# A change to a kernel

A Trainium2 kernel in raw Bass. Each change is traced through the code before it is run; then its result is given, and at the end why.

## The inputs

From the reference program:

~~~python
kernel_name = 'mk_seq_preln_d2_jaxref_r4_984b71'
~~~

The reference program's inputs, by name, type and shape:

~~~text
L0_attn_x: float32 [8, 1024, 256]
L0_attn_gamma1: float32 [256]
L0_attn_beta1: float32 [256]
L0_attn_wq: float32 [256, 16, 16]
L0_attn_wk: float32 [256, 16, 16]
L0_attn_wv: float32 [256, 16, 16]
L0_attn_wo: float32 [16, 16, 256]
L0_attn_w1: float32 [256, 1024]
L0_attn_b1: float32 [1024]
L0_attn_w2: float32 [1024, 256]
L0_attn_b2: float32 [256]
L0_ffn_Win: float32 [256, 64]
L0_ffn_bin_: float32 [64]
L0_ffn_W1: float32 [64, 16]
L0_ffn_b1: float32 [64, 16]
L0_ffn_W2: float32 [64, 16]
L0_ffn_b2: float32 [64]
L0_ffn_Wout: float32 [64, 256]
L0_ffn_bout: float32 [256]
L1_attn_Wq: float32 [256, 256]
L1_attn_bq: float32 [256]
L1_attn_Wl: float32 [256, 64]
L1_attn_bl: float32 [64]
L1_attn_Wk: float32 [64, 256]
L1_attn_bk: float32 [256]
L1_attn_Wv: float32 [64, 256]
L1_attn_bv: float32 [256]
L1_attn_Wo: float32 [256, 256]
L1_attn_bo: float32 [256]
L1_ffn_Wg: float32 [8, 256, 256]
L1_ffn_Wu: float32 [8, 256, 256]
L1_ffn_Wd: float32 [8, 256, 256]
L1_ffn_Wr: float32 [256, 8]
L1_ffn_temperature: float32 [1]
~~~

## The kernel

This version passes the check below. Parts that the changes do not touch are left out, as marked.

~~~python
# ... lines 1 to 4 stand in the diff
ALU = mybir.AluOpType
ACT = mybir.ActivationFunctionType
F32 = mybir.dt.float32
F16 = mybir.dt.float16
AX_X = mybir.AxisListType.X
P = 128
BATCH, TOKENS, D = 8, 1024, 256
TT = TOKENS // P
NB = 512
IB = TOKENS // NB
KC = D // P
HEADS, DH = 16, 16
# ... lines 17 to 20 left out
LATENT = 64
EXPERTS, EI = 8, 256
ET = EI // P
# ... lines 24 to 35 stand in the diff
SCALE = DH ** -0.5
ZONE_CENTER = 1.0 / math.e
ZONE_LOWER = 0.5 - math.log(4.0 / 3.0)
ZONE_UPPER = 0.5
class Signal:
    def __init__(self, sem, per_batch, at_start=0):
        self.sem, self.per_batch, self.at_start = sem, per_batch, at_start
    def at(self, b, n):
        return b * self.per_batch + self.at_start + n
def build(nc, a, out):
    nc.disable_value_cache = True
    ctx = ExitStack()
    with ctx:
        def sb(name, shape, dt=F32):
            return ctx.enter_context(nc.sbuf_tensor(name, shape, dt))
        def signal(name, per_batch=1, at_start=0):
            return Signal(ctx.enter_context(nc.semaphore(name)), per_batch, at_start)
        def split_weight(name, shape):
            return sb(name + "_hi", shape, F16), sb(name + "_lo", shape, F16)
# ... lines 55 to 59 left out
        wq1 = split_weight("wq1", [P, KC, D])
        wk1 = split_weight("wk1", [LATENT, D])
# ... lines 62 to 78 left out
        bq = sb("bq", [P, KC])
        bk = sb("bk", [P, KC])
        bl = sb("bl", [LATENT, 1])
# ... lines 82 to 87 left out
        ident16 = sb("ident16", [P, P], F16)
        head_mask = sb("head_mask", [P, 2, P])
        ones_tok = sb("ones_tok", [P, P])
        before = sb("before", [P, EXPERTS, EXPERTS])
        eps = sb("eps", [P, 2, TT // 2])
        neg_half = sb("neg_half", [P, TT // 2])
        x_tok = sb("x_tok", [P, TT, D])
        r0 = sb("r0", [P, 2 * TT * D])
# ... lines 96 to 112 stand in the diff
            return region[:, start:start + size].rearrange(pattern, **kw)
        y_tok = view(r0, 0, TT * D, "p (t d) -> p t d", d=D)
        n_tok = view(r0, TT * D, TT * D, "p (t d) -> p t d", d=D)
        probs = view(r0, 0, P_SLOTS * NB, "p (s n) -> p s n", n=NB)
        kv_tok = view(r1, 0, TT * 2 * D, "p (t n) -> p t n", n=2 * D)
        v_aug = view(r1, 0, TT * HEADS * 32, "p (t h c) -> p t h c", h=HEADS, c=32)
        h_ff = view(r2, 0, FT * NB, "p (f n) -> p f n", n=NB)
        attT0 = view(r2, 0, KC * TOKENS, "p (c n) -> p c n", c=KC)
        den0 = view(r2, 2048, 2 * NB, "p (s n) -> p s n", n=NB)
        gtmp = view(r2, 3072, 2 * NB, "p (s n) -> p s n", n=NB)
# ... lines 123 to 143 stand in the diff
        hi_split = signal("hi_split")
        lo_split = signal("lo_split")
        setup_step = signal("setup_step")
# ... lines 147 to 185 left out
        k1_full = signal("k1_full", 4)
        k1_hi_done = signal("k1_hi_done", 4)
        k1_lo_done = signal("k1_lo_done", 4)
        q1_full = signal("q1_full", 4)
        q1_hi_done = signal("q1_hi_done", 4)
        q1_lo_done = signal("q1_lo_done", 4)
# ... lines 192 to 211 stand in the diff
        route_step = signal("route_step", ROUTE_STEPS)
        route_exp = signal("route_exp", 3)
        gate_full = signal("gate_full", EXPERTS * 4)
# ... lines 215 to 218 left out
        moe_done = signal("moe_done", EXPERTS * TT, at_start=1)
        stored = signal("stored", 64, at_start=1)
        def stage(region, start, rows, shape):
            n = math.prod(shape)
            names = "abc"[:len(shape)]
            v = region[0:rows, start:start + n]
# ... lines 225 to 229 left out
        st_kv = stage(r3, 2048, P, [KC, 2 * D])
# ... lines 231 to 260 left out
        plain_loads = [
# ... lines 262 to 267 left out
            (b1[:], column(dr["L0_attn_b1"], P)), (bq[:], column(dr["L1_attn_bq"], P)),
            (bk[:], column(dr["L1_attn_bk"], P)), (bl[:], column(dr["L1_attn_bl"], LATENT)),
# ... lines 270 to 272 left out
        for s in range(2):
            rows = slice(s * M0, (s + 1) * M0)
            plain_loads += [
                (bin2[rows, :], column(dr["L0_ffn_bin_"], M0)),
                (w1p[rows, :], halves(w1p, dr["L0_ffn_W1"])[s]), (b1p[rows, :], halves(b1p, dr["L0_ffn_b1"])[s]),
                (w2p[rows, :], halves(w2p, dr["L0_ffn_W2"])[s]),
            ]
        zeroed_loads = [(wo1[32 * c:32 * c + DH, :, :],
                         dr["L1_attn_Wo"].rearrange("(g c r) n -> c r g n", g=GROUPS, c=GH)[c])
                        for c in range(GH)]
        zeroed_loads.append((wo1[DH:DH + 1, 0, :], dr["L1_attn_bo"].rearrange("(a n) -> a n", a=1)))
        zeroed_loads.append((b2p[0:M0, :], column(dr["L0_ffn_b2"], M0)))
        N_LOADS = sum(len(x[0]) for x in split_plan) + len(plain_loads) + len(zeroed_loads)
# ... lines 286 to 291 stand in the diff
            for loads, _, _ in split_plan:
                for dst, src in loads:
                    sp.dma_start(dst, src).then_inc(weights_loaded.sem, 16)
            with nc.allow_non_contiguous_dma(reason="a few KB of per-partition vectors, once"):
                for dst, src in plain_loads:
                    sp.dma_start(dst, src).then_inc(weights_loaded.sem, 16)
            sp.wait_ge(setup_step.sem, 2)
            with nc.allow_non_contiguous_dma(reason="one of them is a per-partition vector"):
# ... lines 300 to 320 stand in the diff
                      .then_inc(stored.sem, 16)
            sp.wait_ge(stored.sem, BATCH * stored.per_batch + stored.at_start)
        @block.gpsimd
        def _(pool):
            pool.memset(wo1[:], 0.0).then_inc(setup_step.sem, 1)
            pool.memset(b2p[:], 0.0).then_inc(setup_step.sem, 1)
# ... lines 327 to 339 stand in the diff
                               pattern=[[-1, EXPERTS], [1, EXPERTS]], channel_multiplier=0)\
                .then_inc(setup_step.sem, 1)
            mask = head_mask[:].rearrange("p a (h d) -> p a h d", d=DH)
# ... lines 343 to 354 stand in the diff
                for s in range(2):
                    half = slice(s * TT // 2, (s + 1) * TT // 2)
                    pool.wait_ge(stats_done.sem, stats_done.at(b, norm * TT + (s + 1) * TT // 2))
                    pool.tensor_tensor(var_eps[:, half], mv[:, half, 1], eps[:, which_eps, :], ALU.add)\
                        .then_inc(eps_added.sem, 1)
                    pool.wait_ge(eps_added.sem, eps_added.at(b, norm * 2 + s + 1))
                    pool.tensor_tensor(rstd[:, half], var_eps[:, half], neg_half[:], ALU.pow)\
                        .then_inc(rstd_done.sem, 1)
            with pool.Fori(0, BATCH) as b:
                pool.wait_ge(moe_done.sem, moe_done.at(b, 0))
                for s in range(2):
                    half = slice(s * TT // 2, (s + 1) * TT // 2)
                    pool.dma_start(x_tok[:, half, :], x_view[b, :, half, :]).then_inc(x_loaded.sem, 16)
# ... lines 368 to 372 left out
                pool.memset(v_aug[:, :, :, DH:32], 1.0).then_inc(v_ones_done.sem, 1)
                rstds(b, 3, 0)
                pool.wait_ge(norm_done.sem, norm_done.at(b, 4 * TT))
                pool.tensor_tensor(x_tok[:], x_tok[:], bout_all[:].unsqueeze(1).to_broadcast([P, TT, D]),
# ... lines 377 to 380 left out
        def _(act):
            act.wait_ge(weights_loaded.sem, 16 * N_LOADS)
            for _, staged, (hi, _) in split_plan:
                act.activation(hi[:], staged, ACT.Copy).then_inc(hi_split.sem, 1)
            def xT_his(b, n, affine):
                for k in range(4):
# ... lines 387 to 392 left out
                    else:
                        act.activation(dst, bank[XT_BANK[n] + k][:], ACT.Copy).then_inc(xT_hi_done.sem, 1)
            with act.Fori(0, BATCH) as b:
                xT_his(b, 0, True)
                xT_his(b, 1, True)
                for i in range(IB):
                    for f in range(FT):
# ... lines 400 to 403 left out
                        act.activation(h_ff[:, f, :], bank[4 + f % 4][:], ACT.Gelu, bias=b1[:, f:f + 1])\
# ... lines 405 to 411 left out
                for i in range(IB):
                    act.wait_ge(s_full.sem, s_full.at(b, i + 1))
                    act.activation(s_dup[:, i * NB:(i + 1) * NB], bank[4 + i][:], ACT.Identity, bias=bin2[:])\
                        .then_inc(s_done.sem, 1)
                act.wait_ge(s_done.sem, s_done.at(b, 2))
                for k in range(PAIRS):
                    if k >= 2:
                        act.wait_ge(g_done.sem, g_done.at(b, k - 1))
                    act.activation(relu_s[:, k % 2, :], s_dup, ACT.Relu, bias=b1p[:, k:k + 1],
                                   scale=w1p[:, k:k + 1]).then_inc(relu_done.sem, 1)
                xT_his(b, 3, False)
                for i in range(IB):
# ... lines 424 to 465 stand in the diff
                act.wait_ge(route_step.sem, route_step.at(b, ROUTE_DIST))
                act.activation(rt[:, 6], rt[:, 5], ACT.Exp, scale=-1.0 / 0.1).then_inc(route_exp.sem, 1)
                act.activation(rt[:, 7], rt[:, 5], ACT.Exp, scale=-1.0 / 0.3).then_inc(route_exp.sem, 1)
# ... lines 469 to 475 left out
        def _(pe):
            pe.wait_ge(lo_split.sem, N_SPLIT)
            pe.wait_ge(consts_made.sem, 1)
            def split_product(out_ap, stationary, moving):
                chunks = stationary[1]
                terms = [(c, ps, pm) for c in range(chunks) for ps, pm in ((0, 0), (1, 0), (0, 1))]
                for k, (c, ps, pm) in enumerate(terms):
                    last = pe.matmul(out_ap, stationary[0](ps, c), moving(pm, c),
                                     start=(k == 0), stop=(k == len(terms) - 1))
                return last
# ... lines 486 to 493 left out
            def cols(w, lo, hi):
                return (lambda part, c: w[part][:, c, lo:hi], KC)
            def x_cols(lo, hi):
                return lambda part, c: xT[part][:, c, lo:hi]
            with pe.Fori(0, BATCH) as b:
                transposes(b, 1, 0)
                for t in range(TT):
# ... lines 501 to 503 left out
                    split_product(bank[4 + t % 4][:],
                                  (lambda part, c: xT[part][:, c, t * P:(t + 1) * P], KC),
                                  lambda part, c: wkv0[part][:, c, :]).then_inc(kv_full.sem, 1)
                for k in range(4):
                    m, i = divmod(k, IB)
                    split_product(bank[k][:], cols(wq0, m * P, (m + 1) * P),
                                  x_cols(i * NB, (i + 1) * NB)).then_inc(q_full.sem, 1)
# ... lines 511 to 539 left out
                for i in range(IB):
                    pe.wait_ge(xT_lo_done.sem, xT_lo_done.at(b, 8))
                    for f in range(FT):
# ... lines 543 to 545 left out
                        split_product(bank[4 + f % 4][:], cols(w1, f * P, (f + 1) * P),
                                      x_cols(i * NB, (i + 1) * NB)).then_inc(h_full.sem, 1)
# ... lines 548 to 557 left out
                for i in range(IB):
                    pe.wait_ge(xT_lo_done.sem, xT_lo_done.at(b, 8 + 2 * (i + 1)))
                    split_product(bank[4 + i][:], cols(win, 0, 2 * M0),
                                  x_cols(i * NB, (i + 1) * NB)).then_inc(s_full.sem, 1)
# ... lines 562 to 570 left out
                for i in range(IB):
                    pe.wait_ge(xT_lo_done.sem, xT_lo_done.at(b, 12 + 2 * (i + 1)))
# ... lines 573 to 586 stand in the diff
                        at = (2 * tp + t) * P
                        last = split_product(bank[4 + tp][:, t * D:(t + 1) * D],
                                             (lambda part, c: latT[part][:, at:at + P], 1),
                                             lambda part, c: wv1[part][:])
                    last.then_inc(v1_full.sem, 1)
                pe.wait_ge(q1_lo_done.sem, q1_lo_done.at(b, 4))
# ... lines 593 to 657 stand in the diff
                            at = (2 * tp + t) * P
                            last = pe.matmul(bank[tp][:, t * D:(t + 1) * D], oT[:, g, at:at + P], wo1[:, g, :],
                                             start=(g == 0), stop=(g == GROUPS - 1))
# ... lines 661 to 663 left out
                for t in range(TT):
                    pe.wait_ge(xT_lo_done.sem, xT_lo_done.at(b, 16 + 2 * (t // 4 + 1)))
                    last = split_product(bank[0][:, t * EXPERTS:(t + 1) * EXPERTS],
                                         (lambda part, c: xT[part][:, c, t * P:(t + 1) * P], KC),
                                         lambda part, c: wr[part][:, c, :])
                last.then_inc(route_full.sem, 1)
                def gate_up(e):
                    for k in range(4):
                        m, i = divmod(k, IB)
# ... lines 673 to 675 left out
                        for w, at, sig in ((wg, 4, gate_full), (wu, 5, up_full)):
                            split_product(bank[at + 2 * (j % 2)][:],
                                          (lambda part, c: w[part][:, e, c, m * P:(m + 1) * P], KC),
                                          x_cols(i * NB, (i + 1) * NB)).then_inc(sig.sem, 1)
# ... lines 680 to 699 left out
        def _(dve):
            dve.wait_ge(consts_made.sem, 1)
            for k, (_, staged, (hi, lo)) in enumerate(split_plan):
                dve.wait_ge(hi_split.sem, k + 1)
# ... lines 704 to 712 stand in the diff
                for s in range(2):
                    half = range(s * TT // 2, (s + 1) * TT // 2)
                    for t in half:
                        dve.wait_ge(ready.sem, ready.at(b, math.ceil((t + 1) * per_tile)))
                        dve.bn_stats(bn[:, t, :], src[:, t, :]).then_inc(bn_done.sem, 1)
                    dve.wait_ge(bn_done.sem, bn_done.at(b, n * TT + half[-1] + 1))
                    carry_wait()
                    for t in half:
                        dve.bn_aggr(mv[:, t, :], bn[:, t, :]).then_inc(stats_done.sem, 1)
                for t in range(TT):
                    if t % 4 == 0:
                        dve.wait_ge(rstd_done.sem, rstd_done.at(b, n * 2 + t // 4 + 1))
                    dve.tensor_scalar(dst[:, t, :], src[:, t, :], mv[:, t, 0:1], rstd[:, t:t + 1],
                                      ALU.subtract, ALU.mult).then_inc(norm_done.sem, 1)
            def xT_los(b, n, affine):
                for k in range(4):
                    i, c = divmod(k, KC)
                    src = bank[XT_BANK[n] + k][:]
                    at = slice(i * NB, (i + 1) * NB)
                    dve.wait_ge(xT_hi_done.sem, xT_hi_done.at(b, 4 * n + k + 1))
                    if affine:
                        if k >= 2:
                            dve.wait_ge(xT_lo_done.sem, xT_lo_done.at(b, 4 * n + k - 1))
                        dve.tensor_scalar(gtmp[:, k % 2, :], src, gamma[:, c:c + 1], beta[:, c:c + 1],
                                          ALU.mult, ALU.add).then_inc(xT_affine.sem, 1)
# ... lines 738 to 741 left out
            with dve.Fori(0, BATCH) as b:
# ... lines 743 to 756 left out
                for m in range(KC):
                    dve.wait_ge(kvs_full.sem, kvs_full.at(b, m + 1))
                    dve.tensor_tensor(kvsB[:, m], bank[4 + m][:, 0:2 * P].rearrange("p (a n) -> p a n", a=2),
                                      head_mask[:], ALU.mult).then_inc(kvs_done.sem, 1)
                for k in range(4):
# ... lines 762 to 767 left out
                    dve.tensor_tensor(attT0[:, m, i * NB:(i + 1) * NB], bank[2 * (k % 2)][:],
                                      den0[:, k % 2, :], ALU.mult).then_inc(att0_done.sem, 1)
# ... lines 770 to 782 left out
                for n in range(4):
                    pair = slice(2 * n, 2 * n + 2)
# ... lines 785 to 789 left out
                for k in range(PAIRS):
                    dve.wait_ge(relu_done.sem, relu_done.at(b, k + 1))
                    if k == 0:
                        dve.tensor_scalar(g_acc, relu_s[:, 0, :], w2p[:, 0:1], b2p[:], ALU.mult, ALU.add)\
# ... lines 794 to 796 left out
                    dve.scalar_tensor_tensor(out=g_acc, in0=relu_s[:, k % 2, :], scalar=w2p[:, k:k + 1],
                                             in1=g_acc, op0=ALU.mult, op1=ALU.add).then_inc(g_done.sem, 1)
                dve.wait_ge(x_bout_done.sem, x_bout_done.at(b, 1))
                for tp in range(4):
                    pair = slice(2 * tp, 2 * tp + 2)
                    dve.wait_ge(fo_full.sem, fo_full.at(b, tp + 1))
                    dve.tensor_tensor(x_tok[:, pair, :], bank[tp][:].rearrange("p (t d) -> p t d", d=D),
                                      x_tok[:, pair, :], ALU.add).then_inc(x2_done.sem, 1)
                norm(b, 4, x_tok, n_tok, x2_done, 0.5)
                xT_los(b, 3, False)
                for i in range(IB):
                    at = slice(i * NB, (i + 1) * NB)
                    dve.wait_ge(lat_hi_done.sem, lat_hi_done.at(b, i + 1))
# ... lines 810 to 819 stand in the diff
                                                 in1=hi[:, m, at], op0=ALU.add, op1=ALU.subtract)\
                           .then_inc(lo_done.sem, 1)
                for tp in range(4):
                    dve.wait_ge(v1_full.sem, v1_full.at(b, tp + 1))
                    dve.tensor_tensor(v_aug[:, 2 * tp:2 * tp + 2, :, 0:DH],
# ... lines 825 to 871 stand in the diff
                    dve.tensor_tensor(x_tok[:, pair, :], bank[tp][:].rearrange("p (t d) -> p t d", d=D),
                                      x_tok[:, pair, :], ALU.add).then_inc(x3_done.sem, 1)
# ... lines 874 to 881 left out
                def per_expert(v):
                    return v.unsqueeze(2).to_broadcast([P, TT, EXPERTS])
# ... lines 884 to 886 left out
                step(dve.tensor_scalar(z, bank[0][:, 0:TT * EXPERTS].rearrange("p (t e) -> p t e", e=EXPERTS),
                                       rtemp[:], None, ALU.mult))
# ... lines 889 to 928 left out
                def hidden(e):
                    for k in range(4):
# ... lines 931 to 934 left out
                        dve.tensor_tensor(h_moe[:, e % 2, m, i * NB:(i + 1) * NB], silu[:, j % 2, :],
                                          bank[5 + 2 * (j % 2)][:], ALU.mult).then_inc(hmoe_done.sem, 1)
                def weigh(e):
                    for t in range(TT):
# ... lines 939 to 942 left out
                        dve.scalar_tensor_tensor(out=moe_acc[:, t, :], in0=bank[t // 2][:, (t % 2) * D:(t % 2 + 1) * D],
                                                 scalar=route_w[:, t, e:e + 1],
                                                 in1=(moe_acc if e else x_tok)[:, t, :],
                                                 op0=ALU.mult, op1=ALU.add).then_inc(moe_done.sem, 1)
# ... lines 947 to 975 left out
~~~

## The check

Each version is built for the chip and then run in the instruction-level simulator with its race detector on. The run must end, and the outputs must be finite and agree with the reference within bounds. A version can fail by a data race, a semaphore race, a deadlock, NaN or inf, wrong values, a read of memory that it has not written, or a refusal by the build. The simulator fills memory that was never written with NaN and refuses most reads of bytes that still belong to an earlier tile. The race detector takes semaphore waits and drains, with what follows from them, as order. Queue order serves between TensorE's matmuls and transposes, except in the row-tile case below; on another engine it does not order a compute instruction's write after an earlier compute instruction's read, whatever the distance. It also counts as data races, when nothing orders them, two engines on one PSUM bank and 32-partition quadrant, reads included; two matmuls from different row tiles of one tiling mode into one bank and quadrant; and two Pool instructions in which different Q7 cores both read or both write the same 16 partitions, the cores being counted from each operand's start partition. A wait on an engine's compute instruction covers its earlier compute instructions. Most reads of SBUF or PSUM bytes last written under another tensor's name are refused, padding included.

## Change 1, to the kernel above

~~~diff
--- before.py
+++ after.py
@@ -1,4 +1,5 @@
 import math
+import struct
 from contextlib import ExitStack
 import concourse.bass as bass
 from concourse import mybir
@@ -24,12 +25,12 @@
 GROUPS, GH = 4, 4
 HALF = 64
 SPLIT_ROWS = 3 * DH
-STACK_ROWS = SPLIT_ROWS + 2
 MAX_UNIT = 256.0
+PAIR_OF_UNITS = 0x5C005C00
+UNITS = GROUPS * IB
 P_SLOTS = 8
-BURST = GH
-BURSTS = TT * IB
-MAX_TILES = TT * GH * IB
+BURSTS = TT
+MAX_TILES = (TT // IB) * GH * IB
 AHEAD = MAX_TILES + 12
 NORMS = 6
 ROUTE_STEPS = 28
@@ -96,17 +97,20 @@
         r1 = sb("r1", [P, 4096])
         r2 = sb("r2", [P, 4096])
         r3 = sb("r3", [P, 4096])
-        xT = (sb("xT_hi", [P, KC, TOKENS], F16), sb("xT_lo", [P, KC, TOKENS], F16))
+        xT_both = sb("xT", [P, 2, KC, TOKENS], F16)
+        xT = (xT_both[:, 0], xT_both[:, 1])
         qs = sb("q_stack", [P, 2, GH, TOKENS], F16)
         ks = sb("k_stack", [P, 2, GH, TOKENS], F16)
         bn = sb("bn", [P, TT, 6])
         mv = sb("mv", [P, TT, 2])
         var_eps = sb("var_eps", [P, TT])
         rstd = sb("rstd", [P, TT])
-        row_max = sb("row_max", [P, 2, TT, GH, IB])
-        head_max = sb("head_max", [P, TT, GH])
-        m16 = sb("m16", [P, TT, GH, 2], F16)
-        mT = sb("mT", [2 * GH, TOKENS], F16)
+        row_max = sb("row_max", [P, 2, TT // IB, GH, IB])
+        head_max = sb("head_max", [P, TT // IB, GH])
+        m16 = sb("m16", [P, TT // IB, GH, 2], F16)
+        mT = sb("mT", [2 * GH, NB], F16)
+        max_rows = sb("max_rows", [P, GH])
+        zero_cell = sb("zero_cell", [P, 1])
         rt = sb("route", [P, 12, TT, EXPERTS])
         rt1 = sb("route_sums", [P, 6, TT])
         def view(region, start, size, pattern, **kw):
@@ -123,21 +127,23 @@
         s_dup = r2[:, 0:TOKENS]
         relu_s = view(r2, 1024, 2 * TOKENS, "p (s n) -> p s n", s=2)
         g_acc = r2[:, 3072:4096]
-        qkT = [r2[:, 1024 * k:1024 * (k + 1)].bitcast(F16).rearrange("p (c n) -> p c n", c=KC)
-               for k in range(4)]
-        qT_hi, qT_lo, kT_hi, kT_lo = qkT
-        den1 = view(r2, 0, 2 * TOKENS, "p (s n) -> p s n", s=2)
+        qT_hi, qT_lo, kT_hi, kT_lo = [r3[:, 1024 * k:1024 * (k + 1)].bitcast(F16)
+                                      .rearrange("p (c n) -> p c n", c=KC) for k in range(4)]
+        latT = [r2[0:LATENT, 512 * k:512 * (k + 1)].bitcast(F16) for k in range(2)]
+        den1 = view(r2, 0, 2 * NB, "p (s n) -> p s n", s=2)
+        late_words = {2: xT_both[:].bitcast(F32).rearrange("p a c n -> p (a c n)"), 3: r2[:, 2048:4096]}
+        k_stack = [ks[:, 0], ks[:, 1]] + [late_words[g].bitcast(F16).rearrange("p (h n) -> p h n", h=GH)
+                                          for g in (2, 3)]
         h_moe = view(r2, 0, 2 * ET * TOKENS, "p (s m n) -> p s m n", s=2, m=ET)
         qpT = view(r3, 0, KC * TOKENS, "p (c n) -> p c n", c=KC)
         t1 = view(r3, 0, TT * D, "p (t d) -> p t d", d=D)
         add1 = view(r3, 2048, TT * D, "p (t d) -> p t d", d=D)
-        latT = [r3[0:LATENT, 512 * k:512 * (k + 1)].bitcast(F16) for k in range(2)]
         oT = view(r3, 0, GROUPS * TOKENS, "p (g n) -> p g n", g=GROUPS)
         moe_acc = view(r3, 0, TT * D, "p (t d) -> p t d", d=D)
         silu = view(r3, 2048, 2 * NB, "p (s n) -> p s n", n=NB)
         pairs = [view(r3, 3072 + 512 * k, 512, "p (t e f) -> p t e f", e=EXPERTS, f=EXPERTS)
                  for k in range(2)]
-        wait_cell = sb("wait_cell", [P, 3])
+        wait_cell = sb("wait_cell", [P, 4])
         kvsB = view(r3, 2048, KC * 2 * P, "p (c a n) -> p c a n", c=KC, a=2)
         bank = [ctx.enter_context(nc.psum_tensor(f"bank{k}", [P, NB], F32)) for k in range(8)]
         weights_loaded = signal("weights_loaded")
@@ -192,20 +198,23 @@
         v1_full = signal("v1_full", 4)
         v1_done = signal("v1_done", 4)
         v_ones_done = signal("v_ones_done", 1)
-        stack_loaded = [signal(f"stack_loaded{s}", 16 * 6 * GH) for s in range(2)]
-        rows_full = signal("rows_full", GROUPS * MAX_TILES)
-        rows_max_done = signal("rows_max_done", GROUPS * MAX_TILES)
-        max_step = signal("max_step", 2 * GROUPS)
-        m16_done = signal("m16_done", GROUPS)
-        mT_full = signal("mT_full", GROUPS)
-        mT_done = signal("mT_done", GROUPS)
-        m_loaded = signal("m_loaded", 16 * GH * GROUPS)
-        cols_full = signal("cols_full", GROUPS * BURSTS * BURST)
-        exp_done = signal("exp_done", GROUPS * BURSTS * BURST)
-        av_done = signal("av_done", GROUPS * BURSTS)
-        o_done = signal("o_done", 2 * GROUPS)
-        den_step = signal("den_step", 2 * GROUPS)
-        att1_done = signal("att1_done", GROUPS)
+        late_slots_ready = signal("late_slots_ready", 4)
+        q_loaded = [signal(f"q_loaded{slot}", 16 * 2 * 3 * GH) for slot in range(2)]
+        k_loaded = [signal(f"k_loaded{g}", 16 * 3 * GH) for g in range(GROUPS)]
+        rows_full = signal("rows_full", UNITS * MAX_TILES)
+        rows_max_done = signal("rows_max_done", UNITS * MAX_TILES)
+        max_step = signal("max_step", 2 * UNITS)
+        m16_done = signal("m16_done", UNITS)
+        mT_full = signal("mT_full", UNITS)
+        mT_done = signal("mT_done", UNITS)
+        m_loaded = signal("m_loaded", 16 * UNITS)
+        m_cleared = signal("m_cleared", 16 * GROUPS, at_start=1)
+        cols_full = signal("cols_full", UNITS * BURSTS * GH)
+        exp_done = signal("exp_done", UNITS * BURSTS * GH)
+        av_done = signal("av_done", UNITS * BURSTS)
+        o_done = signal("o_done", UNITS)
+        den_step = signal("den_step", 2 * UNITS)
+        att1_done = signal("att1_done", UNITS)
         o1_full = signal("o1_full", 4)
         x3_done = signal("x3_done", 4)
         route_full = signal("route_full", 1)
@@ -286,6 +295,26 @@
         N_SPLIT = len(split_plan)
         x_view = dr["L0_attn_x"].rearrange("b (t p) d -> b p t d", p=P)
         out_view = out.rearrange("b (t p) d -> b p t d", p=P)
+        def stack_rows(g, hh, part):
+            row, at = HALF * (g % 2) + DH * hh, HALF * (g // 2) + DH * part
+            return slice(row, row + DH), slice(at, at + DH)
+        def load_q(eng, g):
+            for hh in range(GH):
+                for part in range(3):
+                    rows, at = stack_rows(g, hh, part)
+                    eng.dma_start(qs[at, g % 2, hh, :], (qT_hi, qT_lo, qT_hi)[part][rows, g // 2, :])\
+                       .then_inc(q_loaded[g % 2].sem, 16)
+        def load_k(eng, g):
+            for hh in range(GH):
+                for part in range(3):
+                    rows, at = stack_rows(g, hh, part)
+                    eng.dma_start(k_stack[g][at, hh, :], (kT_hi, kT_hi, kT_lo)[part][rows, g // 2, :])\
+                       .then_inc(k_loaded[g].sem, 16)
+        def load_maxima(eng, u):
+            g, ib = divmod(u, IB)
+            at = HALF * (g // 2) + SPLIT_ROWS
+            eng.dma_start(qs[at:at + 2 * GH, g % 2, :, ib * NB:(ib + 1) * NB],
+                          mT[:].unsqueeze(1).to_broadcast([2 * GH, GH, NB])).then_inc(m_loaded.sem, 16)
         block = ctx.enter_context(nc.Block())
         @block.sync
         def _(sp):
@@ -300,21 +329,26 @@
                 for dst, src in zeroed_loads:
                     sp.dma_start(dst, src).then_inc(weights_loaded.sem, 16)
             with sp.Fori(0, BATCH) as b:
+                sp.wait_ge(m_cleared.sem, m_cleared.at(b, 0))
+                sp.wait_ge(k1_lo_done.sem, k1_lo_done.at(b, 2))
+                load_k(sp, 0)
+                sp.wait_ge(q1_lo_done.sem, q1_lo_done.at(b, 2))
+                load_q(sp, 1)
                 sp.wait_ge(q1_lo_done.sem, q1_lo_done.at(b, 4))
+                load_q(sp, 3)
+                load_k(sp, 1)
                 sp.wait_ge(k1_lo_done.sem, k1_lo_done.at(b, 4))
-                for s in range(2):
-                    for hh in range(GH):
-                        rows = slice(HALF * s + DH * hh, HALF * s + DH * (hh + 1))
-                        for part, (q_src, k_src) in enumerate(((qT_hi, kT_hi), (qT_lo, kT_hi), (qT_hi, kT_lo))):
-                            at = slice(HALF * s + DH * part, HALF * s + DH * (part + 1))
-                            sp.dma_start(qs[at, :, hh, :], q_src[rows, :, :]).then_inc(stack_loaded[s].sem, 16)
-                            sp.dma_start(ks[at, :, hh, :], k_src[rows, :, :]).then_inc(stack_loaded[s].sem, 16)
+                sp.wait_ge(late_slots_ready.sem, late_slots_ready.at(b, 4))
+                load_k(sp, 2)
+                load_k(sp, 3)
+                for u in range(1, UNITS):
+                    sp.wait_ge(mT_done.sem, mT_done.at(b, u + 1))
+                    load_maxima(sp, u)
+                sp.wait_ge(exp_done.sem, exp_done.at(b, UNITS * BURSTS * GH))
                 for g in range(GROUPS):
-                    sp.wait_ge(mT_done.sem, mT_done.at(b, g + 1))
-                    for hh in range(GH):
-                        at = HALF * (g % 2) + SPLIT_ROWS
-                        sp.dma_start(qs[at:at + 2, g // 2, hh, :], mT[2 * hh:2 * hh + 2, :])\
-                          .then_inc(m_loaded.sem, 16)
+                    at = HALF * (g // 2) + SPLIT_ROWS
+                    sp.dma_start(qs[at:at + 2 * GH, g % 2], qs[at + 2 * GH:at + 4 * GH, g % 2])\
+                      .then_inc(m_cleared.sem, 16)
                 for tp in range(4):
                     sp.wait_ge(moe_done.sem, moe_done.at(b, (EXPERTS - 1) * TT + 2 * tp + 2))
                     sp.dma_start(out_view[b, :, 2 * tp:2 * tp + 2, :], moe_acc[:, 2 * tp:2 * tp + 2, :])\
@@ -327,13 +361,29 @@
             pool.memset(ident[:], 0.0).then_inc(setup_step.sem, 1)
             pool.memset(head_mask[:], 1.0).then_inc(setup_step.sem, 1)
             pool.memset(before[:], 0.0).then_inc(setup_step.sem, 1)
-            pool.memset(ks[:], MAX_UNIT).then_inc(setup_step.sem, 1)
+            pool.memset(ks[:], 0.0).then_inc(setup_step.sem, 1)
             pool.memset(qs[:], 0.0).then_inc(setup_step.sem, 1)
             pool.memset(ones_tok[:], 1.0).then_inc(setup_step.sem, 1)
             pool.memset(eps[:, 0, :], 1e-5).then_inc(setup_step.sem, 1)
             pool.memset(eps[:, 1, :], 1e-6).then_inc(setup_step.sem, 1)
             pool.memset(neg_half[:], -0.5).then_inc(setup_step.sem, 1)
-            pool.wait_ge(setup_step.sem, 11)
+            pool.memset(zero_cell[:], 0.0).then_inc(setup_step.sem, 1)
+            pair = float(struct.unpack("f", struct.pack("I", PAIR_OF_UNITS))[0])
+            pool.memset(max_rows[:], pair).then_inc(setup_step.sem, 1)
+            pool.wait_ge(setup_step.sem, 13)
+            for s in range(2):
+                half = max_rows[HALF * s:HALF * (s + 1), :]
+                pool.affine_select(out=half, in_=half, compare_op=ALU.is_ge, fill=0.0, base=-SPLIT_ROWS,
+                                   pattern=[[-2, GH]], channel_multiplier=1).then_inc(setup_step.sem, 1)
+            pool.wait_ge(setup_step.sem, 15)
+            for s in range(2):
+                half = max_rows[HALF * s:HALF * (s + 1), :]
+                pool.affine_select(out=half, in_=half, compare_op=ALU.is_ge, fill=0.0, base=SPLIT_ROWS + 1,
+                                   pattern=[[2, GH]], channel_multiplier=-1).then_inc(setup_step.sem, 1)
+            pool.wait_ge(setup_step.sem, 17)
+            for slot in range(2):
+                pool.tensor_copy(ks[0:HALF, slot].bitcast(F32), max_rows[0:HALF, :].unsqueeze(2)
+                                 .to_broadcast([HALF, GH, TOKENS // 2])).then_inc(setup_step.sem, 1)
             pool.affine_select(out=ident[:], in_=ident[:], compare_op=ALU.not_equal, fill=1.0, base=0,
                                pattern=[[-1, P]], channel_multiplier=1).then_inc(setup_step.sem, 1)
             pool.affine_select(out=before[:], in_=before[:], compare_op=ALU.is_ge, fill=1.0, base=0,
@@ -343,12 +393,12 @@
             pool.affine_select(out=mask, in_=mask, compare_op=ALU.is_ge, fill=0.0, base=0,
                                pattern=[[0, 2], [-DH, P // DH], [0, DH]], channel_multiplier=1)\
                 .then_inc(setup_step.sem, 1)
-            pool.wait_ge(setup_step.sem, 14)
+            pool.wait_ge(setup_step.sem, 22)
             pool.affine_select(out=mask, in_=mask, compare_op=ALU.is_ge, fill=0.0, base=DH - 1,
                                pattern=[[0, 2], [DH, P // DH], [0, DH]], channel_multiplier=-1)\
                 .then_inc(setup_step.sem, 1)
             pool.tensor_copy(ident16[:], ident[:]).then_inc(setup_step.sem, 1)
-            pool.wait_ge(setup_step.sem, 16)
+            pool.wait_ge(setup_step.sem, 24)
             pool.wait_ge(weights_loaded.sem, 16 * N_LOADS)
             pool.memset(eps[:, 0, :], 1e-5).then_inc(consts_made.sem, 1)
             def rstds(b, norm, which_eps):
@@ -424,42 +474,62 @@
                     act.wait_ge(lat_full.sem, lat_full.at(b, i + 1))
                     act.activation(latT[0][:, i * NB:(i + 1) * NB], bank[i][0:LATENT, :], ACT.Identity,
                                    bias=bl[:]).then_inc(lat_hi_done.sem, 1)
-                for k in range(4):
-                    m, i = divmod(k, IB)
-                    act.wait_ge(k1_full.sem, k1_full.at(b, k + 1))
-                    act.activation(kT_hi[:, m, i * NB:(i + 1) * NB], bank[4 + k][:], ACT.Identity,
-                                   bias=bk[:, m:m + 1]).then_inc(k1_hi_done.sem, 1)
-                for k in range(4):
-                    m, i = divmod(k, IB)
-                    act.wait_ge(q1_full.sem, q1_full.at(b, k + 1))
-                    act.activation(qT_hi[:, m, i * NB:(i + 1) * NB], bank[k][:], ACT.Identity,
-                                   bias=bq[:, m:m + 1]).then_inc(q1_hi_done.sem, 1)
-                def maxima_to_rows(g):
-                    act.wait_ge(mT_full.sem, mT_full.at(b, g + 1))
-                    if g:
-                        act.wait_ge(m_loaded.sem, m_loaded.at(b, 16 * GH * g))
-                    act.activation(mT[:], bank[5][:].bitcast(F16)[0:2 * GH, :], ACT.Copy)\
+                for m in range(KC):
+                    for k in (2 * m, 2 * m + 1):
+                        i = k % IB
+                        act.wait_ge(k1_full.sem, k1_full.at(b, k + 1))
+                        act.activation(kT_hi[:, m, i * NB:(i + 1) * NB], bank[4 + k][:], ACT.Identity,
+                                       bias=bk[:, m:m + 1]).then_inc(k1_hi_done.sem, 1)
+                    for k in (2 * m, 2 * m + 1):
+                        i = k % IB
+                        act.wait_ge(q1_full.sem, q1_full.at(b, k + 1))
+                        act.activation(qT_hi[:, m, i * NB:(i + 1) * NB], bank[k][:], ACT.Identity,
+                                       bias=bq[:, m:m + 1]).then_inc(q1_hi_done.sem, 1)
+                act.wait_ge(m_cleared.sem, m_cleared.at(b, 0))
+                act.wait_ge(q1_lo_done.sem, q1_lo_done.at(b, 2))
+                load_q(act, 0)
+                act.wait_ge(q1_lo_done.sem, q1_lo_done.at(b, 4))
+                load_q(act, 2)
+                for g in (2, 3):
+                    words = late_words[g]
+                    act.activation(words[0:HALF, :], zero_cell[0:HALF, :].to_broadcast([HALF, 2048]),
+                                   ACT.Copy).then_inc(late_slots_ready.sem, 1)
+                    act.activation(words[HALF + 32:P, :].rearrange("p (h n) -> p h n", h=GH),
+                                   max_rows[HALF + 32:P, :].unsqueeze(2).to_broadcast([32, GH, 512]),
+                                   ACT.Copy).then_inc(late_slots_ready.sem, 1)
+                def maxima_to_rows(u):
+                    act.wait_ge(mT_full.sem, mT_full.at(b, u + 1))
+                    if u:
+                        act.wait_ge(m_loaded.sem, m_loaded.at(b, 16 * u))
+                    act.activation(mT[:], bank[5][:].bitcast(F16)[0:2 * GH, 0:NB], ACT.Copy)\
                         .then_inc(mT_done.sem, 1)
-                def out_of_group(g):
-                    for i in range(IB):
-                        act.wait_ge(av_done.sem, av_done.at(b, BURSTS * (g + 1)))
-                        act.activation(oT[:, g, i * NB:(i + 1) * NB], bank[6 + i][:], ACT.Copy)\
-                            .then_inc(o_done.sem, 1)
+                def out_of_unit(u):
+                    g, ib = divmod(u, IB)
+                    act.wait_ge(av_done.sem, av_done.at(b, BURSTS * (u + 1)))
+                    if u == 0:
+                        for slot in range(2):
+                            act.wait_ge(q_loaded[slot].sem, q_loaded[slot].at(b, 16 * 2 * 3 * GH))
+                        for q in range(GROUPS):
+                            act.wait_ge(k_loaded[q].sem, k_loaded[q].at(b, 16 * 3 * GH))
+                    act.activation(oT[:, g, ib * NB:(ib + 1) * NB], bank[6 + ib][:], ACT.Copy)\
+                        .then_inc(o_done.sem, 1)
                 maxima_to_rows(0)
-                for n in range(GROUPS * BURSTS):
-                    g, r = divmod(n, BURSTS)
-                    if r == BURSTS - 2 and g + 1 < GROUPS:
-                        maxima_to_rows(g + 1)
+                act.wait_ge(mT_done.sem, mT_done.at(b, 1))
+                load_maxima(act, 0)
+                for n in range(UNITS * BURSTS):
+                    u, r = divmod(n, BURSTS)
+                    if r == BURSTS - 2 and u + 1 < UNITS:
+                        maxima_to_rows(u + 1)
                     for hh in range(GH):
-                        tile = n * BURST + hh
+                        tile = n * GH + hh
                         act.wait_ge(cols_full.sem, cols_full.at(b, tile + 1))
                         if n >= 2 and hh == 0:
                             act.wait_ge(av_done.sem, av_done.at(b, n - 1))
                         act.activation(probs[:, tile % P_SLOTS, :], bank[2 + tile % 3][:], ACT.Exp,
                                        scale=SCALE).then_inc(exp_done.sem, 1)
-                    if r == 0 and g:
-                        out_of_group(g - 1)
-                out_of_group(GROUPS - 1)
+                    if r == 0 and u:
+                        out_of_unit(u - 1)
+                out_of_unit(UNITS - 1)
                 xT_his(b, 4, False)
                 act.wait_ge(route_step.sem, route_step.at(b, ROUTE_Z))
                 act.activation(rt[:, 1], rt[:, 0], ACT.Exp, scale=-1.0).then_inc(route_exp.sem, 1)
@@ -573,14 +643,13 @@
                     split_product(bank[i][0:LATENT, :], (lambda part, c: wl[part][:, c, :], KC),
                                   x_cols(i * NB, (i + 1) * NB)).then_inc(lat_full.sem, 1)
                 pe.wait_ge(lat_lo_done.sem, lat_lo_done.at(b, 2))
-                for k in range(4):
-                    m, i = divmod(k, IB)
-                    split_product(bank[4 + k][:], (lambda part, c: wk1[part][:, m * P:(m + 1) * P], 1),
-                                  lambda part, c: latT[part][:, i * NB:(i + 1) * NB]).then_inc(k1_full.sem, 1)
-                for k in range(4):
-                    m, i = divmod(k, IB)
-                    split_product(bank[k][:], cols(wq1, m * P, (m + 1) * P),
-                                  x_cols(i * NB, (i + 1) * NB)).then_inc(q1_full.sem, 1)
+                for m in range(KC):
+                    for i in range(IB):
+                        split_product(bank[4 + 2 * m + i][:], (lambda part, c: wk1[part][:, m * P:(m + 1) * P], 1),
+                                      lambda part, c: latT[part][:, i * NB:(i + 1) * NB]).then_inc(k1_full.sem, 1)
+                    for i in range(IB):
+                        split_product(bank[2 * m + i][:], cols(wq1, m * P, (m + 1) * P),
+                                      x_cols(i * NB, (i + 1) * NB)).then_inc(q1_full.sem, 1)
                 for tp in range(4):
                     pe.wait_ge(k1_lo_done.sem, k1_lo_done.at(b, tp + 1))
                     for t in range(2):
@@ -593,65 +662,66 @@
                 pe.wait_ge(v1_done.sem, v1_done.at(b, 4))
                 pe.wait_ge(v_ones_done.sem, v_ones_done.at(b, 1))
                 def row_tile(n):
-                    g, r = divmod(n, MAX_TILES)
-                    it, hh, jb = r // (GH * IB), (r // IB) % GH, r % IB
-                    lo = HALF * (g % 2)
-                    if r == 0 and g < 2:
-                        pe.wait_ge(stack_loaded[g % 2].sem, stack_loaded[g % 2].at(b, 16 * 6 * GH))
+                    u, r = divmod(n, MAX_TILES)
+                    g, ib = divmod(u, IB)
+                    it, hh, jb = (TT // IB) * ib + r // (GH * IB), (r // IB) % GH, r % IB
+                    if r == 0 and ib == 0:
+                        pe.wait_ge(q_loaded[g % 2].sem, q_loaded[g % 2].at(b, 16 * 2 * 3 * GH))
+                        pe.wait_ge(k_loaded[g].sem, k_loaded[g].at(b, 16 * 3 * GH))
                     if n >= 2:
                         pe.wait_ge(rows_max_done.sem, rows_max_done.at(b, n - 1))
-                    pe.matmul(bank[n % 2][:], qs[lo:lo + SPLIT_ROWS, g // 2, hh, it * P:(it + 1) * P],
-                              ks[lo:lo + SPLIT_ROWS, g // 2, hh, jb * NB:(jb + 1) * NB],
+                    pe.matmul(bank[n % 2][:], qs[:, g % 2, hh, it * P:(it + 1) * P],
+                              k_stack[g][:, hh, jb * NB:(jb + 1) * NB],
                               start=True, stop=True).then_inc(rows_full.sem, 1)
-                def maxima(g):
-                    pe.wait_ge(m16_done.sem, m16_done.at(b, g + 1))
-                    if g:
-                        pe.wait_ge(mT_done.sem, mT_done.at(b, g))
-                    for it in range(TT):
+                def maxima(u):
+                    pe.wait_ge(m16_done.sem, m16_done.at(b, u + 1))
+                    if u:
+                        pe.wait_ge(mT_done.sem, mT_done.at(b, u))
+                    for it in range(TT // IB):
                         last = pe.transpose(bank[5][:].bitcast(F16)[0:2 * GH, it * P:(it + 1) * P],
                                             m16[:, it].rearrange("p h s -> p (h s)"), ident16[:])
                     last.then_inc(mT_full.sem, 1)
                 def column_tile(n, hh):
-                    g, r = divmod(n, BURSTS)
-                    jt, ib = divmod(r, IB)
-                    lo = HALF * (g % 2)
-                    tile = n * BURST + hh
+                    u, jt = divmod(n, BURSTS)
+                    g, ib = divmod(u, IB)
+                    tile = n * GH + hh
                     if tile >= 3:
                         pe.wait_ge(exp_done.sem, exp_done.at(b, tile - 2))
-                    pe.matmul(bank[2 + tile % 3][:], ks[lo:lo + STACK_ROWS, g // 2, hh, jt * P:(jt + 1) * P],
-                              qs[lo:lo + STACK_ROWS, g // 2, hh, ib * NB:(ib + 1) * NB],
+                    pe.matmul(bank[2 + tile % 3][:], k_stack[g][:, hh, jt * P:(jt + 1) * P],
+                              qs[:, g % 2, hh, ib * NB:(ib + 1) * NB],
                               start=True, stop=True).then_inc(cols_full.sem, 1)
                 def values(n):
-                    g, r = divmod(n, BURSTS)
-                    jt, ib = divmod(r, IB)
-                    if r == 0 and g:
-                        pe.wait_ge(o_done.sem, o_done.at(b, 2 * g))
-                    pe.wait_ge(exp_done.sem, exp_done.at(b, (n + 1) * BURST))
+                    u, jt = divmod(n, BURSTS)
+                    g, ib = divmod(u, IB)
+                    if jt == 0 and u >= 2:
+                        pe.wait_ge(o_done.sem, o_done.at(b, u - 1))
+                    pe.wait_ge(exp_done.sem, exp_done.at(b, (n + 1) * GH))
                     for hh in range(GH):
                         last = pe.matmul(bank[6 + ib][32 * hh:32 * hh + 32, :], v_aug[:, jt, GH * g + hh, :],
-                                         probs[:, (n * BURST + hh) % P_SLOTS, :], start=(jt == 0),
+                                         probs[:, (n * GH + hh) % P_SLOTS, :], start=(jt == 0),
                                          stop=(jt == TT - 1))
                     last.then_inc(av_done.sem, 1)
+                pe.wait_ge(m_cleared.sem, m_cleared.at(b, 0))
                 for n in range(AHEAD):
                     row_tile(n)
                     if n == MAX_TILES + 5:
                         maxima(0)
-                for n in range(GROUPS * BURSTS):
-                    g, r = divmod(n, BURSTS)
+                for n in range(UNITS * BURSTS):
+                    u, r = divmod(n, BURSTS)
                     if r == 0:
-                        pe.wait_ge(m_loaded.sem, m_loaded.at(b, 16 * GH * (g + 1)))
-                    if r == BURSTS - 2 and g + 1 < GROUPS:
-                        maxima(g + 1)
+                        pe.wait_ge(m_loaded.sem, m_loaded.at(b, 16 * (u + 1)))
+                    if r == BURSTS - 2 and u + 1 < UNITS:
+                        maxima(u + 1)
                     for hh in range(GH):
                         column_tile(n, hh)
-                        if AHEAD + 4 * n + hh < GROUPS * MAX_TILES:
+                        if AHEAD + 4 * n + hh < UNITS * MAX_TILES:
                             row_tile(AHEAD + 4 * n + hh)
                     if n:
                         values(n - 1)
-                values(GROUPS * BURSTS - 1)
-                pe.wait_ge(rows_max_done.sem, rows_max_done.at(b, GROUPS * MAX_TILES))
-                pe.wait_ge(exp_done.sem, exp_done.at(b, GROUPS * BURSTS * BURST))
-                pe.wait_ge(att1_done.sem, att1_done.at(b, GROUPS))
+                values(UNITS * BURSTS - 1)
+                pe.wait_ge(rows_max_done.sem, rows_max_done.at(b, UNITS * MAX_TILES))
+                pe.wait_ge(exp_done.sem, exp_done.at(b, UNITS * BURSTS * GH))
+                pe.wait_ge(att1_done.sem, att1_done.at(b, UNITS))
                 for tp in range(4):
                     for t in range(2):
                         for g in range(GROUPS):
@@ -704,9 +774,10 @@
                 dve.tensor_tensor(lo[:], staged, hi[:], ALU.subtract).then_inc(lo_split.sem, 1)
             dve.memset(wait_cell[:, 1:2], 0.0).then_inc(moe_done.sem, moe_done.at_start)
             dve.memset(wait_cell[:, 2:3], 0.0).then_inc(stored.sem, stored.at_start)
+            dve.memset(wait_cell[:, 3:4], 0.0).then_inc(m_cleared.sem, m_cleared.at_start)
             dve.reciprocal(rtemp[:], temp_all[:]).then_inc(setup_step.sem, 1)
             dve.wait_ge(lo_split.sem, N_SPLIT)
-            dve.wait_ge(setup_step.sem, 17)
+            dve.wait_ge(setup_step.sem, 25)
             def carry_wait():
                 dve.memset(wait_cell[:, 0:1], 0.0)
             def norm(b, n, src, dst, ready, per_tile):
@@ -810,10 +881,11 @@
                     dve.scalar_tensor_tensor(out=latT[1][:, at], in0=bank[i][0:LATENT, :], scalar=bl[:],
                                              in1=latT[0][:, at], op0=ALU.add, op1=ALU.subtract)\
                        .then_inc(lat_lo_done.sem, 1)
-                for hi, lo, bias, first, hi_done, lo_done in ((kT_hi, kT_lo, bk, 4, k1_hi_done, k1_lo_done),
-                                                              (qT_hi, qT_lo, bq, 0, q1_hi_done, q1_lo_done)):
-                    for k in range(4):
-                        m, i = divmod(k, IB)
+                for m, (hi, lo, bias, first, hi_done, lo_done) in [
+                        (m, x) for m in range(KC) for x in ((kT_hi, kT_lo, bk, 4, k1_hi_done, k1_lo_done),
+                                                            (qT_hi, qT_lo, bq, 0, q1_hi_done, q1_lo_done))]:
+                    for i in range(IB):
+                        k = 2 * m + i
                         at = slice(i * NB, (i + 1) * NB)
                         dve.wait_ge(hi_done.sem, hi_done.at(b, k + 1))
                         dve.scalar_tensor_tensor(out=lo[:, m, at], in0=bank[first + k][:], scalar=bias[:, m:m + 1],
@@ -825,47 +897,42 @@
                                       bank[4 + tp][:].rearrange("p (t h c) -> p t h c", t=2, c=DH),
                                       bv_all[:].rearrange("p (h c) -> p h c", c=DH).unsqueeze(1)
                                       .to_broadcast([P, 2, HEADS, DH]), ALU.add).then_inc(v1_done.sem, 1)
-                def group_maxima(g):
-                    dve.wait_ge(rows_max_done.sem, rows_max_done.at(b, MAX_TILES * (g + 1)))
-                    if g:
-                        dve.wait_ge(mT_full.sem, mT_full.at(b, g))
-                    dve.tensor_reduce(head_max[:], row_max[:, g % 2], AX_X, ALU.max).then_inc(max_step.sem, 1)
-                    dve.wait_ge(max_step.sem, max_step.at(b, 2 * g + 1))
+                def unit_maxima(u):
+                    dve.wait_ge(rows_max_done.sem, rows_max_done.at(b, MAX_TILES * (u + 1)))
+                    if u:
+                        dve.wait_ge(mT_full.sem, mT_full.at(b, u))
+                    dve.tensor_reduce(head_max[:], row_max[:, u % 2], AX_X, ALU.max).then_inc(max_step.sem, 1)
+                    dve.wait_ge(max_step.sem, max_step.at(b, 2 * u + 1))
                     dve.tensor_scalar(m16[:, :, :, 0], head_max[:], -1.0 / MAX_UNIT, None, ALU.mult)\
                        .then_inc(max_step.sem, 1)
-                    dve.wait_ge(max_step.sem, max_step.at(b, 2 * g + 2))
+                    dve.wait_ge(max_step.sem, max_step.at(b, 2 * u + 2))
                     dve.scalar_tensor_tensor(out=m16[:, :, :, 1], in0=head_max[:], scalar=-1.0 / MAX_UNIT,
                                              in1=m16[:, :, :, 0], op0=ALU.mult, op1=ALU.subtract)\
                        .then_inc(m16_done.sem, 1)
-                def normalise(g):
-                    dve.wait_ge(o_done.sem, o_done.at(b, 2 * g + 2))
-                    if g:
-                        dve.wait_ge(att1_done.sem, att1_done.at(b, g))
+                def normalise(u):
+                    g, ib = divmod(u, IB)
+                    o = oT[:, g, ib * NB:(ib + 1) * NB]
+                    dve.wait_ge(o_done.sem, o_done.at(b, u + 1))
+                    if u:
+                        dve.wait_ge(att1_done.sem, att1_done.at(b, u))
                     carry_wait()
-                    dve.stream_shuffle(den1[:, 0, :], oT[:, g, :], mask=[DH] * 32).then_inc(den_step.sem, 1)
-                    dve.wait_ge(den_step.sem, den_step.at(b, 2 * g + 1))
+                    dve.stream_shuffle(den1[:, 0, :], o, mask=[DH] * 32).then_inc(den_step.sem, 1)
+                    dve.wait_ge(den_step.sem, den_step.at(b, 2 * u + 1))
                     dve.reciprocal(den1[:, 1, :], den1[:, 0, :]).then_inc(den_step.sem, 1)
-                    dve.wait_ge(den_step.sem, den_step.at(b, 2 * g + 2))
-                    dve.tensor_tensor(oT[:, g, :], oT[:, g, :], den1[:, 1, :], ALU.mult)\
-                       .then_inc(att1_done.sem, 1)
-                for s in range(2):
-                    dve.wait_ge(stack_loaded[s].sem, stack_loaded[s].at(b, 16 * 6 * GH))
-                for n in range(GROUPS * MAX_TILES):
-                    g, r = divmod(n, MAX_TILES)
+                    dve.wait_ge(den_step.sem, den_step.at(b, 2 * u + 2))
+                    dve.tensor_tensor(o, o, den1[:, 1, :], ALU.mult).then_inc(att1_done.sem, 1)
+                for n in range(UNITS * MAX_TILES):
+                    u, r = divmod(n, MAX_TILES)
                     it, hh, jb = r // (GH * IB), (r // IB) % GH, r % IB
                     dve.wait_ge(rows_full.sem, rows_full.at(b, n + 1))
-                    if r == 0 and g >= 2:
-                        dve.wait_ge(m16_done.sem, m16_done.at(b, g - 1))
-                    dve.tensor_reduce(row_max[:, g % 2, it, hh, jb:jb + 1], bank[n % 2][:], AX_X, ALU.max)\
+                    if r == 0 and u >= 2:
+                        dve.wait_ge(m16_done.sem, m16_done.at(b, u - 1))
+                    dve.tensor_reduce(row_max[:, u % 2, it, hh, jb:jb + 1], bank[n % 2][:], AX_X, ALU.max)\
                        .then_inc(rows_max_done.sem, 1)
                     if r == MAX_TILES - 1:
-                        group_maxima(g)
-                    for done in range(GROUPS):
-                        if n == AHEAD + 4 * (BURSTS * (done + 1) + 2):
-                            normalise(done)
-                for g in range(GROUPS):
-                    if AHEAD + 4 * (BURSTS * (g + 1) + 2) >= GROUPS * MAX_TILES:
-                        normalise(g)
+                        unit_maxima(u)
+                for u in range(UNITS):
+                    normalise(u)
                 for tp in range(4):
                     pair = slice(2 * tp, 2 * tp + 2)
                     dve.wait_ge(o1_full.sem, o1_full.at(b, tp + 1))
~~~

### Trace

1. Hunks in order.
   - Constants: UNITS = 8, BURSTS = 8, MAX_TILES = 4·4·2 = 32, AHEAD = 44.
   - Buffers: one `xT_both`; halved `row_max`, `head_max`, `m16`, `mT`; new `max_rows`, `zero_cell`.
   - Views: q/k transposes go to r3, `latT` to r2, `k_stack` 2 and 3 over xT and r2[2048:4096], `den1` is 512 wide.
   - Semaphores are renamed, with `m_cleared` starting at 1.
   - Loader helpers are added; the SP loads and clears are new.
   - Pool setup builds `max_rows` with new counts.
   - ACT gets interleaved k/q, loads, late-slot fills and unit copies.
   - PE interleaves m and uses K=128 stacks.
   - DVE gets interleaved lo parts, unit maxima, and `normalise` at the end.

2. Setup counts. Memsets: wo1, b2p, ident, head_mask, before, ks, qs, ones_tok, two eps and neg_half make 11; two more make 13, matching `wait_ge(setup_step.sem, 13)`. Two selects give 15, two more 17, two ks copies 19, ident 20, before 21, mask 22. Mask and ident16 give 24, and the DVE reciprocal gives 25. All of these constants agree.

3. Do Pool cores clash on the selects that start at partition 64? Counted from the start partition, core 0 serves 64–79 there, whereas full-height memsets use core 4. The memsets lie behind the wait for 13, stage two behind 15, and the later full-height selects behind 17. Halves of one stage touch disjoint partitions. The ks copies start at 0, so their cores match the full-height layout. No pair is left open.

4. `max_rows` contents: p−48−2h ≥ 0 and 49−p+2h ≥ 0 leave rows 48+2h and 49+2h of each half, with p taken from the operand's start. The Trainium skill does not say how affine_select counts a partition offset; in-half counting is what `base=-SPLIT_ROWS` assumes. 0x5C005C00 is a normal fp32, two fp16 values of 256. The copies are fp32 to fp32, and `ks[0:64, slot].bitcast(F32)` is [64,4,512], equal to the broadcast shape.

5. Are all 128 rows of each stack written? ks is memset to 0, then rows 0–63 get the maxima pattern, then 48 rows are loaded. In late slots, ACT writes rows 0–63 zero and rows 96–127 from `max_rows`; DMA writes 64–111 for g = 2, 3, all heads and 1024 tokens. Thus 64–95 come from DMA, 112–119 hold units, 120–127 zero. qs rows 56–63 and 120–127 stay at the memset zero. Every byte is finite, and bytes stay under the names xT and r2.

6. Arithmetic. Groups 0 and 2 share q slot 0 in different halves. The foreign half meets zero rows in k. Heads: row HALF·(g%2)+16hh of chunk g//2 is head 4g+hh, matching `GH * g + hh`. Parts hi·hi, lo·hi, hi·lo are kept. mT row 2h+s meets 256 only for head h, so the column tile adds −max.

7. Could a row tile see a nonzero maximum of its own group? `load_maxima(u)` writes only columns of ib, after `mT_done` u+1, hence after transposes queued behind all row tiles of u. u=0: `maxima(0)` comes after row tile 37, so 0–31 are done; tiles 32–43 read columns 512–767. u=4 writes rows 112–119, slot 0, columns 0–511; column tiles of u=0 are long past, and row tiles in flight then are u=5, columns 512 up. u=7: slot 1, columns 512 up, whose other reader u=3 is finished. Between batches, the clears copy rows 56–63 over 48–55 (and 120–127 over 112–119), and PE waits on `m_cleared.at(b, 0)`, 64b+1, before any row tile. The order stands.

8. The clears wait for `exp_done` 256. That follows the last column tile, and row tile 255 is issued at n = 52, earlier on PE. The next batch's q and k loads on SP and ACT both wait for `m_cleared`. The first batch gets its 1 from a DVE memset issued after `consts_made`, so setup writes to qs and ks precede the loads.

9. xT overwritten too soon? ACT fills after `q1_lo_done` 4, so the q1 and latent matmuls have ended. SP loads k 2 and 3 after `late_slots_ready` 4. PE waits for `k_loaded[g]`. The next xT writer, n=4, comes after the attention. For r2, `relu_s` readers on DVE and `g_acc` readers on PE precede q1. ACT writes `latT[0]` over `s_dup`, which ACT itself read; DVE waited on `relu_done` for all pairs before norm 4 and so before `lat_full`. That chain gives the order that the ACT queue would not.

10. r3 now holds qT and kT, then oT. `out_of_unit(0)` waits for both `q_loaded` at 384 and four `k_loaded` at 192, so DMA reads are finished before oT[0] lands. Last uses of `add1` and `t1` are in left-out lines; any on DVE or PE precede norm 4 or `k1_full`.

11. Interleaved projections: k=2m+i, banks 4+k and k. DVE order k m0, q m0, k m1, q m1 makes `k1_lo_done` 2 and `q1_lo_done` 2 mean chunk 0. `load_k(sp, 0)` and `load_q(sp, 1)` need only chunk 0; groups 2 and 3 wait for 4. PE has no wait inside the interleave. Banks 0 and 1 are protected by `lat_lo_done` 2.

12. Deadlock over maxima? `maxima(u)` is reached at n = 8(u−1)+6, where row tiles below 44+32(u−1)+24 = 32u+36 have been issued; unit u ends at 32u+32. DVE's `unit_maxima(u)` needs `mT_full` u, from `maxima(u-1)`, earlier. ACT at the same n waits for mT before its exps; PE issues the transposes before that n's columns. `mT_done` and `m_loaded` alternate, so ACT's and SP's increments on `m_loaded` never overlap. PE reaches u=7 with `m_loaded` 128, supplied.

13. Banks 6 and 7: u ≥ 2 waits for `o_done` u−1, covering unit u−2 on the same bank. `out_of_unit(u-1)` waits for av 8u, from `values(8u-1)`, whose own wait is for the exps through n=8u−1. Probs slots: n ≥ 2 waits for av n−1. Bank 5 holds 512 fp16 columns, guarded by `mT_done`. Row-max slot reuse waits for `m16_done` u−1; `head_max` and `m16` reuse waits for `mT_full`.

14. `normalise` after all row tiles: PE needs `att1_done` 8 only after its loop, and `o_done` reaches 8 without `normalise`. `den1` overwrites latT words, whose PE readers DVE awaited by `v1_full`; k_stack[3] starts at 2048, above den1's 1024 words.

15. Legality: ACT fills start at 0 and 96; the broadcast DMA repeats only its source; each destination element is named once; DMAs issue from SP and ACT. SBUF shrinks.

16. Forecast: the version should pass. The riskiest new access is the late k stack written over xT, closed by ACT's wait on `q1_lo_done` 4 and SP's on `late_slots_ready`. Remaining doubt lies in the half-offset select and the unseen readers of `add1`.

Verdict before the run: it passes the check (chance of passing: 84 in 100).

### Result

The version failed with a semaphore race.

~~~text
SemaphoreRace: The program ends on core 0 but no engine of the core is ordered after these semaphore increments. Wait for each on core 0 before the program ends (a plain Pool drain also waits for Pool's own DMAs):
  semaphore $166 m_cleared: SP (I-250) (incremented it to 465), SP (I-251) (incremented it to 481), SP (I-252) (incremented it to 497), SP (I-253) (incremented it to 513)
~~~

## Trying a fix

The message says that the program ends with four SP increments of `m_cleared`, to 465, 481, 497 and 513, that no engine is ordered after. They come from the change's new clearing DMAs in `for g in range(GROUPS)`, each adding 16. `m_cleared` starts at 1 and gains 64 a batch, so batch 7 begins at 449 and its four clears give exactly those values. The only printed waits, `m_cleared.at(b, 0)` on SP, ACT and PE, cover the clears of the preceding batch; after batch 7 no further pass waits. SP's closing wait names only `stored`. A repair needs one wait for 8 * 64 + 1 = 513. SP's closing place serves best, since a wait inside the loop would hold back each batch's stores. The new `q_loaded`, `k_loaded` and `m_loaded` have waits within their own batch.

~~~diff
--- before.py
+++ after.py
@@ -355,4 +355,5 @@
                       .then_inc(stored.sem, 16)
             sp.wait_ge(stored.sem, BATCH * stored.per_batch + stored.at_start)
+            sp.wait_ge(m_cleared.sem, BATCH * m_cleared.per_batch + m_cleared.at_start)
         @block.gpsimd
         def _(pool):
~~~

The added wait asks for 513, the full count after four clears in each of eight batches plus the starting 1, so SP is ordered after every listed increment. It cannot deadlock: the clears depend on `exp_done` alone and are issued before the final stores. The message comes at the program's end and names only `m_cleared`, so the loops appear to have run without another race. Wrong values may still show, since outputs are compared afterwards. Chance of passing: 92 in 100.

The patched version passed the check.

The run confirms that a closing wait for 513 ends the message; the patched version was not run on a chip. The patch cures the fault and gives up no printed overlap. "Depend on `exp_done` alone" is false: SP passes its `mT_done` waits first. "A wait inside the loop would hold back each batch's stores" fails for one put after the stores, say on `m_cleared.at(b, 64)`, another place to mend.

## Why change 1 failed

The deciding rule is that an engine must be ordered after every DMA's semaphore increment before the program ends, and it comes from the message. The wait on `stored` does not stand in here: SP's last line had it, and the message still names the `m_cleared` increments. Before the change, `stack_loaded` and `m_loaded` were awaited in their own batch, and `stored` by SP's last line.

Harm on a chip is unclear and not run; nothing printed reads the cleared rows after the last batch.

The trace in hindsight. Step 8 fell short. It followed `m_cleared` from the clears to the next batch ("The next batch's q and k loads on SP and ACT both wait for `m_cleared`") and checked the first batch's starting 1, but never ran the last trip. Step 7 likewise took the clears only "between batches" and quoted 64b+1 without putting in b = 7, where it gives 449. Both assumed a following batch.

The printed code showed the gap: `sp.wait_ge(stored.sem, BATCH * stored.per_batch + stored.at_start)` is the closing wait of the stores, and `m_cleared` had no twin of it until the patched version. Step 16 placed the doubt in the half-offset select and unseen readers of `add1`; neither stopped the patched version. The setup totals of step 2 and the maxima schedule of step 12 hold.

To carry over. When a change adds DMAs with semaphore increments, run the last loop trip too, and see that some engine is ordered after each of these increments before the program ends. For a DMA semaphore that is awaited only at the head of the next trip, compare its total after the last trip with the largest value that any wait asks for.
